# A change to a kernel

A Trainium2 kernel in Tile for eight cores. Each change is traced through the code before it is run; then its result is given, and at the end why.

## The inputs

From the reference program:

~~~python
kernel_name = 'mk_perceiver_d1_seqx_r2_171e0f'
~~~

The reference program's inputs, by name, type and shape, before any split over the cores:

~~~text
x: bfloat16 [16, 64, 512]
ctx_1024: bfloat16 [16, 1601, 512]
L0_xattn_Wq: bfloat16 [512, 512]
L0_xattn_Wk: bfloat16 [512, 512]
L0_xattn_Wv: bfloat16 [512, 512]
L0_xattn_Wp: bfloat16 [512, 512]
L0_xattn_bp: bfloat16 [512]
L0_attn_Wq: bfloat16 [512, 512]
L0_attn_bq: bfloat16 [512]
L0_attn_Wk: bfloat16 [512, 512]
L0_attn_bk: bfloat16 [512]
L0_attn_Wv: bfloat16 [512, 512]
L0_attn_bv: bfloat16 [512]
L0_attn_Wo: bfloat16 [512, 512]
L0_attn_bo: bfloat16 [512]
L0_ffn_W_fc: bfloat16 [2048, 512]
L0_ffn_W_proj: bfloat16 [512, 2048]
~~~

## The kernel

This version passes the check below.

~~~python
from fractions import Fraction
import ml_dtypes
import numpy as np
import concourse.bass as bass
from concourse import mybir
from concourse.kernels.custom_comms.operand import DstId, remote_transfer
from concourse.libnrt import CoreAddress, get_dma_mask_from_physical, logical_to_physical_core_id
from concourse.masks import make_identity
B3 = ("core_a", "core_b", "hbm")
BF = mybir.dt.bfloat16
F32 = mybir.dt.float32
AF = mybir.ActivationFunctionType
OP = mybir.AluOpType
NH, HD, D, NQ, NK, NB = 16, 32, 512, 64, 1601, 2
FF = 2048
EPS = 1e-5
SC = HD ** -0.5
def input_shard_spec():
    return {"x": (B3, None, None), "ctx_1024": (B3, None, None)}
def lif_thresholds(beta=Fraction(9, 10), thr=Fraction(1), steps=5):
    pieces = [(None, None, Fraction(0), Fraction(0), 0)]
    for _ in range(steps):
        new = []
        for lo, hi, a, c, n in pieces:
            cuts = [lo]
            if a > 0:
                t = (thr - c) / a
                if (lo is None or t > lo) and (hi is None or t < hi):
                    cuts.append(t)
            cuts.append(hi)
            for l, h in zip(cuts, cuts[1:]):
                fired = (a > 0 and l is not None and a * l + c >= thr) or (a == 0 and c > thr)
                a2, c2 = beta * a + 1, beta * c - (thr if fired else 0)
                t = (thr - c2) / a2
                if (l is None or t > l) and (h is None or t < h):
                    new.append((l, t, a2, c2, n))
                    new.append((t, h, a2, c2, n + 1))
                else:
                    new.append((l, h, a2, c2, n + (l is not None and a2 * l + c2 >= thr)))
        pieces = new
    out = []
    for (_, h, _, _, n), (l, _, _, _, m) in zip(pieces, pieces[1:]):
        assert h == l and m >= n
        out += [float(h)] * (m - n)
    assert len(out) == steps and pieces[0][4] == 0
    return out
def tables():
    bf = ml_dtypes.bfloat16
    bias = -(2.0 ** np.linspace(-4.0, -0.3, NH))[:, None] * np.arange(NQ)[None, :]
    E = np.repeat(np.exp(bias).reshape(2, 2, 4, NQ).transpose(1, 3, 0, 2).reshape(128, 8)[:, :, None], HD, axis=2).astype(bf)
    ind = np.zeros((4, 128), bf)
    ali = np.zeros((4, 4, 2, NQ), bf)
    for half in range(2):
        a = np.stack([np.stack([bias[4 * (2 * gh + half) + r] for gh in range(2)]) for r in range(4)]) / SC
        hi = a.astype(bf)
        ali[half], ali[2 + half] = hi, (a - hi.astype(np.float64)).astype(bf)
        ind[half, half * 64:half * 64 + 64] = ind[2 + half, half * 64:half * 64 + 64] = 1
    sel = np.zeros((128, 2, NQ), bf)
    for r in range(4):
        for gh in range(2):
            sel[32 * r + gh, gh, :] = 1
    return {"E": E, "ind": ind, "ali": ali, "sel": sel}
def kernel(tc, ins, outs):
    nc = tc.nc
    PS = bass.MemoryType.PSUM
    x, ctx = ins["x"], ins["ctx_1024"]
    cf = ctx.rearrange("b s d -> (b s) d")
    xf = x.rearrange("b s d -> (b s) d")
    taus = lif_thresholds()
    consts = tables()
    with (
        tc.tile_pool(name="w", bufs=1) as wp,
        tc.tile_pool(name="work", bufs=1) as wk,
        tc.tile_pool(name="pt", bufs=3) as ptp,
        tc.tile_pool(name="pm", bufs=3, space=PS) as pm,
        tc.tile_pool(name="pa", bufs=1, space=PS) as pa,
    ):
        nc.scalar.preload_act_table_set("natural_log_exp_and_others")
        def wload(name, shape=(128, 4, 512)):
            return wp.tile(list(shape), BF, name=name)
        yT = wload("yT", (128, 4, NB * NK + 14))
        ytail = wload("ytail", (128, 4, 16))
        x_all = wload("x_all", (128, 512))
        x_row = wload("x_row", (64, 2, 512))
        Wk, Wv, Wq, Wp = (wload(n) for n in ("Wk", "Wv", "Wq", "Wp"))
        aq, ak, av, ao = (wload(n) for n in ("aqT", "akT", "avT", "aoT"))
        fc = wload("fcT", (128, 4, FF))
        pj = wload("pjT", (128, 16, 512))
        bpr, bor = wload("bpr", (64, 512)), wload("bor", (64, 512))
        bq, bk, bv = (wload(n, (128, 4)) for n in ("bq", "bk", "bv"))
        E, ind, ali, sel = (wload(n, c.shape) for n, c in consts.items())
        def natural(w):
            return w.rearrange("(k p) e -> p k e", p=128)
        def tr(out, in_):
            nc.sync.dma_start_transpose(out=out, in_=in_)
        def ytr(a, b):
            tr(yT[:, :, a:b], cf[a:b, :])
        nc.scalar.dma_start(out=Wk[:], in_=natural(ins["L0_xattn_Wk"]))
        ytr(0, 256)
        ytr(256, 512)
        nc.scalar.dma_start(out=x_all[:], in_=xf)
        nc.scalar.dma_start(out=Wv[:], in_=natural(ins["L0_xattn_Wv"]))
        ytr(512, 1024)
        nc.scalar.dma_start(out=Wq[:], in_=natural(ins["L0_xattn_Wq"]))
        for a, b in ((1024, 1616), (1616, 2128), (2128, 2640), (2640, 3200)):
            ytr(a, b)
        tr(ytail[:], cf[3186:3202, :])
        nc.gpsimd.tensor_copy(yT[:, :, 3200:3202], ytail[:, :, 14:16])
        nc.sync.dma_start(out=Wp[:], in_=natural(ins["L0_xattn_Wp"]))
        nc.sync.dma_start(out=x_row[:], in_=x.rearrange("b s d -> s b d"))
        nc.sync.dma_start(out=bpr[:], in_=ins["L0_xattn_bp"][:].partition_broadcast(64))
        nc.sync.dma_start(out=bor[:], in_=ins["L0_attn_bo"][:].partition_broadcast(64))
        for t, (n, c) in zip((E, ind, ali, sel), consts.items()):
            nc.sync.dma_start(out=t[:], in_=nc.inline_tensor(c, name="tbl_" + n)[:])
        with nc.allow_non_contiguous_dma(reason="small bias columns"):
            for t, n in ((bq, "bq"), (bk, "bk"), (bv, "bv")):
                nc.sync.dma_start(out=t[:], in_=ins["L0_attn_" + n].rearrange("(k p) -> p k", p=128))
        for t, n in ((aq, "Wq"), (ak, "Wk"), (av, "Wv"), (ao, "Wo")):
            tr(t[:], ins["L0_attn_" + n][:, :])
        for i in range(4):
            tr(fc[:, :, i * 512:(i + 1) * 512], ins["L0_ffn_W_fc"][i * 512:(i + 1) * 512, :])
        for i in range(4):
            tr(pj[:, i * 4:(i + 1) * 4, :], ins["L0_ffn_W_proj"][:, i * 512:(i + 1) * 512])
        ident = wload("ident", (128, 128))
        make_identity(nc, ident[:])
        ones = wload("ones", (128, 32))
        nc.gpsimd.memset(ones[:], 1.0)
        epsc = wp.tile([128, 1], F32, name="epsc")
        nc.gpsimd.memset(epsc[:], EPS)
        negm = wload("negm", (128, 4, 32))
        nc.gpsimd.memset(negm[:], 0.0)
        def mm(shape, dtype=F32, tag="mm"):
            return pm.tile(list(shape), dtype, tag=tag, name=tag)
        def wtile(shape, dtype, tag):
            return wk.tile(list(shape), dtype, tag=tag, name=tag)
        def rstd_of(mv, n):
            rs = wtile([n, 2], F32, "rs")
            nc.scalar.activation(rs[:, 0:1], mv[:, 1:2], AF.Ln, bias=epsc[:n, :])
            nc.scalar.activation(rs[:, 1:2], rs[:, 0:1], AF.Exp, scale=-0.5)
            return rs[:, 1:2]
        def ln_apply_T(X, mv, n, tag):
            rs = rstd_of(mv, n)
            xn = wtile([n, 512], BF, "xn" + tag)
            for c in range(2):
                cs = slice(c * 256, (c + 1) * 256)
                nc.vector.tensor_scalar(xn[:, cs], X[:, cs], mv[:, 0:1], rs, OP.subtract, OP.mult)
            tp = mm([128, 4, n], BF)
            for k in range(4):
                nc.tensor.transpose(tp[:, k, :], xn[:, k * 128:(k + 1) * 128], ident[:n, :n])
            xT = wtile([128, 4, n], BF, "xT" + tag)
            nc.vector.tensor_copy(xT[:], tp[:])
            return xT
        def recip(out, in_, tag):
            l = wtile([128, 256], F32, tag)
            nc.scalar.activation(l[:], in_, AF.Ln)
            nc.scalar.activation(out, l[:], AF.Exp, scale=-1.0)
        KT = wload("KT", (128, 4, NB * NK))
        V = wload("V", (128, 26, 512))
        QT = wload("QT", (128, 4, 128))
        res = wload("res", (128, 2, 256))
        def kproj(b, c):
            k0 = b * NK + c * 512
            k1 = min(k0 + 512, (b + 1) * NK)
            for g in range(4):
                p = mm([128, 512])
                for k in range(4):
                    nc.tensor.matmul(p[:, :k1 - k0], lhsT=Wk[:, k, g * 128:(g + 1) * 128], rhs=yT[:, k, k0:k1], start=k == 0, stop=k == 3)
                (nc.scalar.copy if g == 3 else nc.vector.tensor_copy)(KT[:, g, k0:k1], p[:, :k1 - k0])
                yield
        def vproj(b, t):
            k0 = b * NK + t * 128
            n = min(128, (b + 1) * NK - k0)
            p = mm([128, 512])
            for k in range(4):
                nc.tensor.matmul(p[:n, :], lhsT=yT[:, k, k0:k0 + n], rhs=Wv[:, k, :], start=k == 0, stop=k == 3)
            (nc.scalar.copy if t % 2 else nc.vector.tensor_copy)(V[:n, b * 13 + t, :], p[:n, :])
        def scores(b, ts):
            sc = pa.tile([128, 4, 512], F32, tag="sc", name="sc")
            for i, t in enumerate(ts):
                k0 = b * NK + t * 128
                n = min(128, (b + 1) * NK - k0)
                for g in range(4):
                    for r in range(4):
                        nc.tensor.matmul(sc[:n, r, i * 256 + g * 64:i * 256 + g * 64 + 64], lhsT=KT[r * 32:(r + 1) * 32, g, k0:k0 + n],
                                         rhs=QT[r * 32:(r + 1) * 32, g, b * 64:(b + 1) * 64], start=True, stop=True, tile_position=(r * 32, 0))
            n = min(128, NK - ts[0] * 128)
            pt = ptp.tile([128, 4, 512], BF, tag="pt", name="pt")
            w = 256 * len(ts)
            nc.scalar.activation(pt[:n, :, :w], sc[:n, :, :w], AF.Exp, scale=SC)
            if len(ts) == 1:
                return pt, pt
            ps = ptp.tile([128, 4, 256], BF, tag="ps", name="ps")
            nc.vector.tensor_add(ps[:], pt[:, :, 0:256], pt[:, :, 256:512])
            return pt, ps
        def pv(b, ts, pts, acc):
            pt, ps = pts
            for i, t in enumerate(ts):
                n = min(128, NK - t * 128)
                last = t == 12
                for g in range(4):
                    for r in range(4):
                        h = 4 * g + r
                        nc.tensor.matmul(acc[r * 32:(r + 1) * 32, g * 64:(g + 1) * 64], lhsT=V[:n, b * 13 + t, h * 32:(h + 1) * 32],
                                         rhs=pt[:n, r, i * 256 + g * 64:i * 256 + (g + 1) * 64], start=False, stop=last,
                                         tile_position=(0, r * 32), skip_group_check=True)
            for r in range(4):
                nc.tensor.matmul(acc[r * 32:(r + 1) * 32, 256:512], lhsT=ones[:n, :], rhs=ps[:n, r, 0:256],
                                 start=False, stop=last, tile_position=(0, r * 32), skip_group_check=True)
        accs = {}
        def xattn(b):
            accs[b] = acc = pa.tile([128, 512], F32, tag="acc", name="acc")
            nc.vector.memset(acc[:], 0.0)
            pend = None
            for c in range(7):
                ts = [2 * c, 2 * c + 1] if c < 6 else [12]
                if c % 2 == 0:
                    yield from kproj(b, c // 2)
                for t in ts:
                    vproj(b, t)
                    yield
                if c == 0 and b == 0:
                    prologue()
                pt = scores(b, ts)
                if pend:
                    pv(b, *pend, acc)
                yield
                pend = (ts, pt)
            pv(b, *pend, acc)
            yield
        xb = wp.tile([64, 2, 512], F32, name="xb")
        bo2 = wp.tile([64, 512], F32, name="bo2")
        bvr = wload("bvr", (128, 4, 64))
        def prologue():
            st = wtile([128, 6], F32, "st")
            nc.vector.bn_stats(st[:], x_all[:])
            mv = wtile([128, 2], F32, "mv")
            nc.vector.bn_aggr(mv[:], st[:])
            xT = ln_apply_T(x_all, mv, 128, "a")
            p = mm([128, 4, 128])
            for g in range(4):
                for k in range(4):
                    nc.tensor.matmul(p[:, g, :], lhsT=Wq[:, k, g * 128:(g + 1) * 128], rhs=xT[:, k, :], start=k == 0, stop=k == 3)
            nc.vector.tensor_copy(QT[:], p[:])
        def side():
            nc.gpsimd.tensor_add(xb[:], x_row[:], bpr[:].unsqueeze(1).to_broadcast([64, 2, 512]))
            nc.gpsimd.tensor_copy(bvr[:], bv[:].unsqueeze(2).to_broadcast([128, 4, 64]))
            p = mm([64, 512])
            for k in range(4):
                nc.tensor.matmul(p[:], lhsT=bvr[:, k, :], rhs=ao[:, k, :], start=k == 0, stop=k == 3)
            nc.vector.tensor_add(bo2[:], p[:], bor[:])
        def out_proj(aT, W, add, tag):
            X = wtile([64, 512], F32, tag)
            st = wtile([64, 2, 6], F32, "st2")
            for c in range(2):
                cs = slice(c * 256, (c + 1) * 256)
                p = mm([64, 256])
                for g in range(4):
                    nc.tensor.matmul(p[:], lhsT=aT[:, g, :], rhs=W[:, g, cs], start=g == 0, stop=g == 3)
                nc.vector.tensor_add(X[:, cs], p[:], add[:, cs])
                nc.vector.bn_stats(st[:, c, :], X[:, cs])
            mv = wtile([64, 2], F32, "mv2")
            nc.vector.bn_aggr(mv[:], st[:].rearrange("p a b -> p (a b)"))
            return X, mv
        def v4(ap):
            return ap.rearrange("p (g q) -> p g q", g=4)
        def tail(b):
            acc = accs[b]
            aT = wtile([128, 4, 64], BF, "aT")
            rec = wtile([128, 256], F32, "rec")
            recip(rec[:], acc[:, 256:512], "lns")
            nc.vector.tensor_tensor(aT[:], v4(acc[:, 0:256]), v4(rec[:]), OP.mult)
            yield
            x1, mv = out_proj(aT, Wp, xb[:, b, :], "x1")
            x1b = wtile([64, 512], F32, "x1b")
            nc.gpsimd.tensor_add(x1b[:], x1[:], bo2[:])
            yield
            n1 = ln_apply_T(x1, mv, 64, "b")
            yield
            qk = []
            for w, bias, nm in ((aq, bq, "q2"), (ak, bk, "k2")):
                p = mm([128, 4, 64])
                for g in range(4):
                    for k in range(4):
                        nc.tensor.matmul(p[:, g, :], lhsT=w[:, k, g * 128:(g + 1) * 128], rhs=n1[:, k, :], start=k == 0, stop=k == 3)
                t = wtile([128, 4, 64], BF, nm)
                nc.vector.tensor_tensor(t[:], p[:], bias[:].unsqueeze(2).to_broadcast([128, 4, 64]), OP.add)
                qk.append(t)
            yield
            sq = pa.tile([128, 4, 512], F32, tag="sc", name="sc")
            for r in range(4):
                nc.tensor.matmul(sq[:, r, 0:128], lhsT=ind[:], rhs=ali[:, r, :, :], start=True, stop=False, skip_group_check=True)
            for g in range(4):
                for r in range(4):
                    h0 = (g % 2) * 64
                    nc.tensor.matmul(sq[h0:h0 + 64, r, (g // 2) * 64:(g // 2) * 64 + 64], lhsT=qk[0][r * 32:(r + 1) * 32, g, :], rhs=qk[1][r * 32:(r + 1) * 32, g, :],
                                     start=False, stop=True, tile_position=(r * 32, h0), skip_group_check=True)
            nc.vector.tensor_reduce(negm[:, :, 0:2], sq[:, :, 0:128].rearrange("p r (c k) -> p r c k", c=2), mybir.AxisListType.X, OP.max, negate=True)
            p = mm([128, 256])
            for k in range(4):
                for b2 in range(2):
                    nc.tensor.matmul(p[b2 * 64:(b2 + 1) * 64, :], lhsT=n1[:, k, :], rhs=av[:, k, :].rearrange("p (a b e) -> p b a e", a=2, b=2)[:, b2],
                                     start=k == 0, stop=k == 3, tile_position=(0, b2 * 64), skip_group_check=True)
            v2 = wtile([128, 8, HD], BF, "v2")
            nc.vector.tensor_tensor(v2[:], p[:].rearrange("p (h d) -> p h d", h=8), E[:], OP.mult)
            yield
            mp = mm([128, 128], BF)
            nc.tensor.transpose(mp[:], negm[:].rearrange("p r c -> p (r c)"), ident[:])
            mT = wtile([128, 128], BF, "mT")
            nc.vector.tensor_copy(mT[:], mp[:])
            sc = pa.tile([128, 4, 512], F32, tag="sc", name="sc")
            hs = [(a, b2, r) for a in range(2) for b2 in range(2) for r in range(4)]
            for a, b2, r in hs:
                nc.tensor.matmul(sc[b2 * 64:(b2 + 1) * 64, r, a * 64:(a + 1) * 64], lhsT=qk[1][r * 32:(r + 1) * 32, 2 * a + b2, :], rhs=qk[0][r * 32:(r + 1) * 32, 2 * a + b2, :],
                                 start=a == 0, stop=False, tile_position=(r * 32, b2 * 64), skip_group_check=True)
            for a, b2, r in hs:
                nc.tensor.matmul(sc[b2 * 64:(b2 + 1) * 64, r, a * 64:(a + 1) * 64], lhsT=sel[r * 32:(r + 1) * 32, a, :], rhs=mT[r * 32:(r + 1) * 32, b2 * 64:(b2 + 1) * 64],
                                 start=False, stop=True, tile_position=(r * 32, b2 * 64), skip_group_check=True)
            p2 = wtile([128, 4, 128], BF, "p2")
            nc.scalar.activation(p2[:], sc[:, :, 0:128], AF.Exp, scale=SC)
            yield
            o = pa.tile([128, 4, 512], F32, tag="sc", name="sc")
            for bank, lhs in ((2, E), (0, v2)):
                for a, b2, r in hs:
                    nc.tensor.matmul(o[r * 32:(r + 1) * 32, bank + b2, a * 64:(a + 1) * 64], lhsT=lhs[b2 * 64:(b2 + 1) * 64, a * 4 + r, :], rhs=p2[b2 * 64:(b2 + 1) * 64, r, a * 64:(a + 1) * 64],
                                     start=True, stop=True, tile_position=(b2 * 64, r * 32), skip_group_check=True)
            oT = wtile([128, 4, 64], BF, "oT")
            rec = wtile([128, 2, 128], F32, "rec2")
            ln2 = wtile([128, 2, 128], F32, "ln2")
            nc.scalar.activation(ln2[:], o[:, 2:4, 0:128], AF.Ln)
            nc.scalar.activation(rec[:], ln2[:], AF.Exp, scale=-1.0)
            nc.vector.tensor_tensor(oT[:].rearrange("p (a b) q -> p b a q", a=2), o[:, 0:2, 0:128].rearrange("p b (a q) -> p b a q", a=2),
                                    rec[:].rearrange("p b (a q) -> p b a q", a=2), OP.mult)
            yield
            x2, mv = out_proj(oT, ao, x1b, "x2")
            yield
            n2 = ln_apply_T(x2, mv, 64, "c")
            x5 = wtile([128, 256], F32, "x5")
            for c in range(2):
                nc.scalar.mul(x5[c * 64:(c + 1) * 64, :], x2[:, c * 256:(c + 1) * 256], 5.0)
            yield
            hT = wtile([128, 16, 64], BF, "hT")
            for f4 in range(4):
                p = mm([128, 4, 64])
                for f in range(4):
                    ff = f4 * 4 + f
                    for k in range(4):
                        nc.tensor.matmul(p[:, f, :], lhsT=fc[:, k, ff * 128:(ff + 1) * 128], rhs=n2[:, k, :], start=k == 0, stop=k == 3)
                rl = wtile([128, 4, 64], F32, "rl")
                nc.scalar.activation(rl[:], p[:], AF.Relu)
                nc.vector.tensor_tensor(hT[:, f4 * 4:(f4 + 1) * 4, :], rl[:], p[:], OP.mult)
                yield
            ys = []
            for c in range(2):
                y = mm([128, 128])
                for f in range(16):
                    for hf in range(2):
                        c0 = hf * 256 + c * 128
                        nc.tensor.matmul(y[hf * 64:(hf + 1) * 64, :], lhsT=hT[:, f, :], rhs=pj[:, f, c0:c0 + 128], start=f == 0, stop=f == 15,
                                         tile_position=(0, hf * 64), skip_group_check=True)
                ys.append(y)
                if c == 0:
                    yield
            for tau in taus:
                for c, y in enumerate(ys):
                    xs = x5[:, c * 128:(c + 1) * 128]
                    nc.vector.scalar_tensor_tensor(xs, y[:], tau, xs, OP.is_gt, OP.add)
            for c in range(2):
                nc.vector.tensor_scalar(res[:, b, c * 128:(c + 1) * 128], x5[:, c * 128:(c + 1) * 128], 0.2, None, OP.mult)
            yield
        warm = wload("warm", (128, 512))
        nc.vector.memset(warm[:], 0.0)
        every = wload("every", (128, 8, 512))
        nc.gpsimd.memset(every[:], 0.0)
        of = outs[0].rearrange("(r b) s (h c) -> h s r b c", b=2, h=2)
        def send(cc, b):
            slot = cc.sems[b]
            cs = slice(b * 256, (b + 1) * 256)
            nc.gpsimd.tensor_copy(every[:, 0, cs], res[:, b, :])
            for arm in tc.SwitchCoreId([mybir.EngineType.Pool], n=128):
                rank = arm.logical % 8
                phys = [logical_to_physical_core_id(arm.logical - rank + r, arm.node_id_4) for r in range(8)]
                if rank == 0:
                    if b == 0:
                        cc.wait_entry_barrier(synchronizes=[every[:, 1:8, :]])
                    n = sum(get_dma_mask_from_physical(p, phys[0]).bit_count() for p in phys[1:])
                    cc.wait_inc(slot, n, acquire=[every[:, 1:8, cs]])
                else:
                    to = CoreAddress.from_physical(phys[0])
                    cc.remote_dma_fused([remote_transfer(
                        dst_ids=[DstId(rid=to.rid, pnc=to.pnc)], dma_engine_mask=get_dma_mask_from_physical(phys[rank], phys[0]),
                        remote_sem=slot.sem, src=res[:, b, :], dst=every[:, rank, cs])])
        def store(b):
            for h in range(2):
                nc.sync.dma_start(out=of[h, :, :, b, :], in_=every[h * 64:(h + 1) * 64, :, b * 256:(b + 1) * 256])
        PE = {mybir.EngineType.PE}
        with tc.manual_schedule(engines=PE):
            pw = mm([128, 512])
            for _ in range(8):
                nc.tensor.matmul(pw[:], lhsT=warm[:, 0:128], rhs=warm[:], start=True, stop=True)
            for _ in xattn(0):
                pass
            side()
            t0, t1 = tail(0), tail(1)
            for i, _ in enumerate(xattn(1)):
                if i >= 10 and i % 3 == 0:
                    next(t0, None)
            live = True
            while live:
                next(t1)
                live = next(t0, 0) != 0
        with tc.collective(replica_groups=[list(range(8))], shared_outs=[every[:, 1:8, :]], sems=2) as cc:
            send(cc, 0)
            with tc.manual_schedule(engines=PE):
                for _ in t1:
                    pass
            send(cc, 1)
        store(0)
        store(1)
~~~

## The check

Each version is built for the chip and then run in the instruction-level simulator with its race detector on. The run must end, and the outputs must be finite and agree with the reference within bounds. A version can fail by a data race, a semaphore race, a deadlock, NaN or inf, wrong values, a read of memory that it has not written, or a refusal by the build. The simulator fills memory that was never written with NaN and refuses most reads of bytes that still belong to an earlier tile. Tile gives a tile its slot at its first write; tiles of one tag take their slots in the order in which the code first writes them, while other ready work may be reordered; a deadlock over slots is found when the kernel is built.

## Change 1, to the kernel above

~~~diff
--- before.py
+++ after.py
@@ -375,11 +375,11 @@
         def send(cc, b):
             slot = cc.sems[b]
             cs = slice(b * 256, (b + 1) * 256)
-            nc.gpsimd.tensor_copy(every[:, 0, cs], res[:, b, :])
             for arm in tc.SwitchCoreId([mybir.EngineType.Pool], n=128):
                 rank = arm.logical % 8
                 phys = [logical_to_physical_core_id(arm.logical - rank + r, arm.node_id_4) for r in range(8)]
                 if rank == 0:
+                    nc.gpsimd.tensor_copy(every[:, 0, cs], res[:, b, :])
                     if b == 0:
                         cc.wait_entry_barrier(synchronizes=[every[:, 1:8, :]])
                     n = sum(get_dma_mask_from_physical(p, phys[0]).bit_count() for p in phys[1:])
@@ -402,7 +402,7 @@
             side()
             t0, t1 = tail(0), tail(1)
             for i, _ in enumerate(xattn(1)):
-                if i >= 10 and i % 3 == 0:
+                if i >= 30 and i % 3 == 0:
                     next(t0, None)
             live = True
             while live:
~~~

### Trace

1. Hunk one moves `nc.gpsimd.tensor_copy(every[:, 0, cs], res[:, b, :])` from before `tc.SwitchCoreId` into the `rank == 0` arm. It touches `every` slot 0, `res` and the Pool queue. Hunk two changes `i >= 10` to `i >= 30`, so it changes where `tail(0)` is interleaved. It touches the `wk` tags that `tail` uses (bufs=1), `mm` (bufs=3), `sc` and `acc` (bufs=1), and the PE order under `tc.manual_schedule(engines=PE)`.

2. Hunk one, legality: the copy is SBUF to SBUF on Pool, and the switch is over Pool, so the engine is legal. On rank 0 it still precedes `store`. Does any other rank need slot 0? Ranks 1 to 7 send `src=res[:, b, :]` to `every[:, rank, cs]` on rank 0, never from their own slot 0. Their slot 0 now keeps the zeros of `nc.gpsimd.memset(every[:], 0.0)`, which is written memory. Their slots 1 to 7 are zeros too, so their stores were never the assembled answer. The remote writes land in slots 1 to 7, disjoint from the copy. This closes.

3. Hunk two, counts: `xattn(1)` yields 4×4 = 16 times in `kproj`, 13 times after `vproj`, 7 times after `scores`, and once at the end, giving 37 yields, i = 0..36. Formerly `next(t0)` ran at i = 12, 15, ..., 36, nine times. Now it runs at 30, 33 and 36, three times.

4. `tail` yields after: 1 `aT`, 2 `x1b`, 3 `n1`, 4 `qk`, 5 `v2`, 6 `p2`, 7 `oT`, 8 `x2`, 9 `x5`, 10 to 13 the four `f4` passes, 14 the first `y`, 15 the end. In the `while live` loop, trip j therefore runs step j of t1 and then step j+3 of t0 (formerly j+9). Trip 13 finds t0 exhausted, with t1 at step 13 of 15, so `next(t1)` does not raise.

5. Does `acc` (one slot) jam? The memset for b=1 needs the reads of `acc` 0 in step 1 of t0. Those are Ln, Exp and a multiply on ScalarE and VectorE, which are not held to code order. PE has finished `acc` 0 by then, and step 1 has no matmul. `pv` of batch 1 was already emitted at i = 9, before the old i = 12. This closes.

6. Lifetimes under an offset of three: a tag allocated in step s and last read in step e is safe outright if e − s ≤ 2. `aT`, `xTb` (3 to 5), `q2`/`k2` (4 to 6), `v2` (5 to 7), `oT` and `x2` meet that. `x1b` (2 to 8) does not: t1 writes it in trip 2 and t0 reads it in trip 5. Its t1 write just waits on Pool, since PE needs that tile's consumers only from t1 step 9, in trip 9. This one closes.

7. `xTc`, the `n2` of `ln_apply_T(x2, mv, 64, "c")`, spans 9 to 13. t0 writes it in trip 6 and reads it in `rhs=n2[:, k, :]` in trips 7, 8, 9 and 10. t1 allocates it in trip 9, where `nc.vector.tensor_copy(xT[:], tp[:])` is its first write. That write needs the slot, which frees only after t0's `f4 = 3` matmuls.

8. Can those matmuls run first? In trip 10, t1 step 10 comes first: `f4 = 0` matmuls reading t1's `n2`. t0 step 13, its `f4 = 3`, follows. PE is in manual order, so t1's matmuls wait for the t1 `xTc` write, that waits for t0's step 13 matmuls, and those sit behind t1's on PE. This is a cycle. At offset nine, t0's step 13 fell in trip 4, before t1's step 9, so no cycle formed.

9. Other spans: `hT` (10 to 15) also fails the test. t1's write in trip 10 waits for t0's `y` matmuls in trips 11 and 12, while t1's unread `p` tiles pin `mm` slots beside `y`. With three slots, that is a second jam. `x5` (9 to 15) waits likewise, but PE does not read it.

10. Weighing: hunk one appears harmless. The cycle over `xTc` follows from slot count and fixed PE order alone, so it holds on every schedule and should surface at the build, before any value is computed. The forecast is a deadlock.

Verdict before the run: it deadlocks (chance of passing: 4 in 100).

### Result

The version deadlocked.

~~~text
concourse.bass_interp.DeadlockException: Deadlock detected!
Tile x5_2033 (needed by I-2034, InstActivation from kernel.py::339) is waiting for a slot of tag 'x5' (without tag= or offset=, a tile's tag is its name) of pool 'work' (bufs=1); all of that tag's slots are held by x5_1919.
Tile xTc_2031 (needed by I-2032, InstTensorCopy from kernel.py::151) is waiting for a slot of tag 'xTc' (without tag= or offset=, a tile's tag is its name) of pool 'work' (bufs=1); all of that tag's slots are held by xTc_1917.
If the tiles on a line above must be live at the same time, raise bufs= for their tag or give some of them another tag.
Core 0, ins I-2058, InstMatmult from kernel.py::347 deadlocked waiting for instruction I-2032, InstTensorCopy from kernel.py::151 to complete in instruction I-2058
Core 0, ins I-2059, InstMatmult from kernel.py::347 deadlocked waiting for instruction I-2032, InstTensorCopy from kernel.py::151 to complete in instruction I-2059
Core 0, ins I-2059, InstMatmult from kernel.py::347 deadlocked waiting for instruction I-2058, InstMatmult from kernel.py::347 to start in instruction I-2059
Core 0, ins I-2060, InstMatmult from kernel.py::347 deadlocked waiting for instruction I-2059, InstMatmult from kernel.py::347 to start in instruction I-2060
Core 0, ins I-2063, InstMatmult from kernel.py::347 deadlocked waiting for instruction I-2032, Ins
~~~

## Trying a fix

Steps 7 and 8 found it: matmul I-2058 waits for copy I-2032, which needs the slot of `xTc_1917` for `xTc_2031`; `x5_2033` behind `x5_1919` is step 9's secondary wait. Restoring the nine-step lead after `xattn(1)` cures every tag and keeps `i >= 30`.

~~~diff
--- before.py
+++ after.py
@@ -405,4 +405,6 @@
                 if i >= 30 and i % 3 == 0:
                     next(t0, None)
+            for _ in range(6):
+                next(t0)
             live = True
             while live:
~~~

Steps 1 to 3 of t0 run at i = 30, 33 and 36; six more reach step 9. Trip 1 then pairs t1 step 1 with t0 step 10, and trip 6 ends t0 before t1 reaches `hT`, `xTc` or `x5`. Steps 4 to 9 run alone, as t1's last steps already do. The added risks are the later read of `acc` 0, which needs no PE work, and the untested copy inside the rank 0 arm. Both look small. Chance of passing: 88 in 100.

The patched version passed the check.

The run confirms that the nine-step lead removes the cycle and lets the build finish; the patched version was not run on a chip. The patch cures the fault for the check and keeps both hunks. It gives up part of the interleaving: steps 4 to 9 of t0 now stand together on PE. Second slots for `xTc` and `hT` would be another place to mend if SBUF were freed for them first; that was not run here.

## Why change 1 failed

With `bufs=1` in pool `work` and `tc.manual_schedule(engines=PE)` holding PE to code order, the leader's last matmul read of a tile must not stand behind a follower's matmul that needs the next tile of that tag. Before the change, t0 had finished all its steps in trip 6 of `while live`, while t1 had yet to reach its own step 9, so the two never competed for these slots.

On a chip. The build stops while the instructions are being ordered, so no program exists and nothing reaches a chip.

The trace in hindsight. The forecast was right, and steps 7 and 8 decided it. Step 5 has one slip: the reads of `acc` 0 are not "Ln, Exp and a multiply". `recip` runs Exp on `l[:]`, so only the Ln and the multiply read `acc`; its conclusion is unaffected.

Step 9 is right that `hT` would jam as well, but it misses the wait that closes first, through `rl`, which also has one slot. In trip 10 t1's `rl` comes before t0's in code order. It is held until the multiply into t1's `hT`, and that write waits for t0's `y` matmuls. Those need the last quarter of t0's `hT`, whose multiply needs t0's `rl`, and so the slot that t1's `rl` holds. This cycle needs neither the `mm` slots nor the fixed PE order. It was not run separately. In the patched version t0 issues both `y` tiles by trip 6, before any `f4` pass of t1, so that jam is absent too. Since the patch leaves the moved copy alone, its pass also bears out step 2 for the check.

To carry over. When a change alters the lead between two interleaved generators that share single-slot tags under a fixed PE order, recount for each tag whether the leader's last PE read is issued before the follower's first PE instruction that needs the new tile, or needs a slot that stays held while that tile waits. Recount the single-slot tiles of the other engines too, since tiles of one tag are first written in code order: a follower's tile that waits on the leader must not hold a slot that the leader still needs, as `rl` does in the `hT` case.
